# A change to a kernel

A Trainium2 kernel in raw Bass. Each change is traced through the code before it is run; then its result is given, and at the end why.

## The inputs

From the reference program:

~~~python
kernel_name = 'mk_decoder_preln_d1_seqx_r4_2e1123'
~~~

The reference program's inputs, by name, type and shape:

~~~text
x: float32 [32, 112, 256]
ctx_1024: float32 [32, 375, 256]
mask_BxSxS2_ik1: int32 [32, 112, 375]
L0_attn_norm1_w: float32 [256]
L0_attn_Wq: float32 [256, 256]
L0_attn_Wk: float32 [256, 256]
L0_attn_Wv: float32 [256, 256]
L0_attn_beta_w: float32 [256, 1]
L0_attn_beta_b: float32 [1]
L0_attn_Wo: float32 [256, 256]
L0_attn_alpha_logit: float32 [256]
L0_attn_norm2_w: float32 [256]
L0_attn_w_gate: float32 [256, 512]
L0_attn_w_up: float32 [256, 512]
L0_attn_w_down: float32 [512, 256]
L0_xattn_wq: float32 [256, 256]
L0_xattn_wk: float32 [256, 256]
L0_xattn_wv: float32 [256, 256]
L0_xattn_w_out: float32 [256, 256]
L0_ffn_gate_w: float32 [6, 256]
L0_ffn_gate_b: float32 [6]
L0_ffn_ew1: float32 [6, 256, 256]
L0_ffn_ew2: float32 [6, 256, 256]
L0_ffn_ew3: float32 [6, 256, 256]
L0_ffn_fc1: float32 [256, 256]
L0_ffn_fc2: float32 [256, 256]
L0_ffn_fc3: float32 [256, 256]
~~~

## The kernel

This version passes the check below. Parts that the changes do not touch are left out, as marked.

~~~python
from contextlib import ExitStack
import numpy as np
import concourse.bass as bass
from concourse import mybir
ALU = mybir.AluOpType
ACT = mybir.ActivationFunctionType
F32 = mybir.dt.float32
F32R = mybir.dt.float32r
BF16 = mybir.dt.bfloat16
I32 = mybir.dt.int32
AX = mybir.AxisListType.X
P = 128
B, T, D = 32, 112, 256
S2 = 375
HEADS, HD = 16, 16
FF = 512
NE, EW = 6, 256
GB = 4
G = B // GB
GT = GB * T
DC = D // P
FC = FF // P
KC = 3
KP = S2 // KC
S2E = S2 + 1
LEVELS = (2, 4, 8, 16, 32, 64)
BIG = float(2 ** 40)
ROWS = 3 * HD
HPB = 4
LN_EPS, RMS_EPS = 1e-5, 1e-6
M_SLNEG, M_SUNEG, M_LE, M_B1, M_BT = 0, 1, 2, 3, 4
N_MASKS = 5 + len(LEVELS)
# ... lines 33 to 47 left out
def decoder_layer(nc, io, out):
    with ExitStack() as ctx:
        def sb_in(scope):
            return lambda name, shape, dt=F32: scope.enter_context(nc.sbuf_tensor(name, shape, dt))
        def sem(name):
            return ctx.enter_context(nc.semaphore(name))
        sb = sb_in(ctx)
        bank = [ctx.enter_context(nc.psum_tensor(f"bank{i}", [P, 512], F32)) for i in range(8)]
        x = sb("x_res", [T, B, D])
        ident = sb("ident_sb", [P, P])
        pcol = sb("pcol", [P, 4, DC])
# ... lines 59 to 62 left out
        xwq = sb("xwq_sb", [P, DC, D])
        xwk = sb("xwk_sb", [P, DC, D])
# ... lines 65 to 70 left out
        stats = sb("stats", [T, GB, 6])
        mv = sb("mv", [T, GB, 2])
        rs = sb("rs", [T, 2, GB])
# ... lines 74 to 134 left out
        with ExitStack() as scope:
# ... lines 136 to 145 left out
            hid3 = w3("hid3", [P, 2, DC, GT])
        apart = {nc.gpsimd.engine: sem("pool_waited"), nc.vector.engine: sem("dve_waited")}
        names = """x_in w_in1 w_in2 w_in3 c_in setup_pool setup_dve setup_act alpha_t alpha_d
            stat1 var1 rs1 xn1 h1 ht_ps1 ht_act1 ht_dve1 q_ps k_ps v_ps q_sb va_sb v_scan tanh_b ksq kscale_a kscale_b kscale_c kscale
            kt_sb kT_ps vt_ps kT_sb vt_sb gram_ps aq_ps negs cmask tri0a tri0 aT_sb
            xps xsb tps_t tps_tt tri_up triT_up y_ps y_sb oT_ps oT_a oT_d wo_ps x1_sb x1_sq rms_a rms x_plus h2_sb h2t_ps h2t_a h2t_d
            g_ps u_ps silu hid_sb down_ps x_mlp""".split()
        s = {n: sem(n) for n in names}
        s2 = {n: sem("c_" + n) for n in """ctx0 ctx1 ready flags stat rs h hT_ps hT_sb q_ps q_hi q_lo k_ps k_hi k_lo v_ps v_sb qst0 qst1 kst0 kst1
            max_ps smax mt_ps negm negm_in sc_ps exp pv_done pv_ps pv_sb ot_ps rden on onT_ps onT_sb wo_ps x_new""".split()}
        s3 = {n: sem("e_" + n) for n in """stat rs h ht_ps ht_a ht_d lg_ps logit ex den prob cmp rank sel wsum gate g_ps u_ps silu hid d_ps x_new x_out""".split()}
        block = ctx.enter_context(nc.Block())
        def cols(j, width=T):
            return slice(j * width, (j + 1) * width)
        def over_rows(mask):
            return masks[:, mask, :].unsqueeze(1).broadcast_to([T, GB, T])
        def wait_apart(eng, semaphore, value):
            eng.wait_ge(semaphore, value)
            eng.sem_inc(apart[eng.engine], 1)
        def loaded(pair):
            return pair * 48 + 48
        def stacked(pair):
            return pair * 96 + 96
        @block.sync
        def _(sp):
            for g in range(G):
                sp.dma_start(x[:, g * GB:(g + 1) * GB, :], io["x"][g * GB:(g + 1) * GB].rearrange("b t d -> t b d")).then_inc(s["x_in"], 16)
            for tile, name in ((wq, "L0_attn_Wq"), (wk, "L0_attn_Wk"), (wv, "L0_attn_Wv"), (wo, "L0_attn_Wo"),
                               (wgate, "L0_attn_w_gate"), (wup, "L0_attn_w_up"), (wdown, "L0_attn_w_down")):
                sp.dma_start(tile[:], io[name].rearrange("(c p) n -> p c n", p=P)).then_inc(s["w_in1"], 16)
            sp.dma_start(wbeta[:], io["L0_attn_beta_w"]).then_inc(s["w_in1"], 16)
            for tile, name in ((xwq, "xwq"), (xwk, "xwk"), (xwv, "xwv"), (xwo, "xwo")):
# ... lines 178 to 183 left out
            def load_context(pair, par):
                b = pair * 2 + par
                ready = s2["ctx0"] if par == 0 else s2["ctx1"]
                sp.dma_start(ctxT[:, par], io["ctxT"][bass.ds(b, 1)].rearrange("a (c p) k -> p (a c) k", p=P)).then_inc(ready, 16)
                sp.dma_start(maskq[:, par, :], io["mask"][bass.ds(b, 1)].rearrange("a q k -> (a q) k")).then_inc(ready, 16)
                sp.dma_start(maskk[:, par], io["maskT"][bass.ds(b, 1)].rearrange("a (c p) q -> p (a c) q", p=KP)).then_inc(ready, 16)
            def spread_heads(pair, par):
                b = pair * 2 + par
                for tile, src, r, ready, done, n in ((qst, qhi, 0, "q_hi", "qst", T), (qst, qhi, 1, "q_hi", "qst", T), (qst, qlo, 2, "q_lo", "qst", T),
                                                  (kst, khi, 0, "k_hi", "kst", S2), (kst, klo, 1, "k_lo", "kst", S2), (kst, khi, 2, "k_hi", "kst", S2)):
                    sp.wait_ge(s2[ready], b + 1)
                    for m in range(DC):
                        dst = tile[par][r * HD:(r + 1) * HD, cols(m, HEADS // DC), 0:n]
                        sp.dma_start(dst.bitcast(F32), src[:, m].bitcast(F32)).then_inc(s2[f"{done}{par}"], 16)
            def spread_max(pair, par):
                b = pair * 2 + par
                sp.wait_ge(s2["negm"], b + 1)
                sp.dma_start(qst[par][ROWS:ROWS + 1].bitcast(F32), negm[:].bitcast(F32)).then_inc(s2["negm_in"], 16)
            load_context(0, 0)
            load_context(0, 1)
            sp.wait_ge(s2["ready"], 1)
            spread_heads(0, 0)
            with sp.Fori(0, B // 2 - 1) as pair:
                b = pair * 2
                for par in range(2):
                    spread_max(pair, par)
                    spread_heads(pair + par, 1 - par)
                    sp.wait_ge(s2["v_ps"], b + par + 1)
                    sp.wait_ge(s2["flags"], b + par + 1)
                    load_context(pair + 1, par)
            spread_max(B // 2 - 1, 0)
            spread_heads(B // 2 - 1, 1)
            spread_max(B // 2 - 1, 1)
            with sp.Fori(0, G) as g:
                sp.wait_ge(s3["x_new"], (g + 1) * (NE + 1))
                sp.dma_start(out[bass.ds(g * GB, GB)].rearrange("b t d -> t b d"), x[:, bass.ds(g * GB, GB), :]).then_inc(s3["x_out"], 16)
            sp.wait_ge(s3["x_out"], 16 * G)
        @block.gpsimd
        def _(pool):
            pool.dma_start(ident[:], io["ident"]).then_inc(s["c_in"], 16)
            pool.dma_start(masks[:], io["masks"]).then_inc(s["c_in"], 16)
            pool.dma_start(keep[:], io["keep"]).then_inc(s["c_in"], 16)
            for n, name in enumerate(("L0_attn_norm1_w", "L0_attn_norm2_w", "L0_attn_alpha_logit")):
                pool.dma_start(pcol[:, n, :], io[name]).then_inc(s["c_in"], 16)
            pool.dma_start(betab[:, 0:1], io["L0_attn_beta_b"].partition_broadcast(T)).then_inc(s["c_in"], 16)
            pool.dma_start(gateb[:], io["L0_ffn_gate_b"].partition_broadcast(T)).then_inc(s["c_in"], 16)
            nc.gpsimd.memset(half[:, 0, :], -0.5)
            nc.gpsimd.memset(half[:, 1, :], 0.5).then_inc(s["setup_pool"], 1)
            pool.wait_ge(s["setup_pool"], 1)
            with pool.Fori(0, G) as g:
                pool.wait_ge(s["var1"], g + 1)
# ... lines 235 to 249 left out
                nc.gpsimd.tensor_scalar(small[:, 5], small[:, 5], 1.0 / D, RMS_EPS, ALU.mult, ALU.add).then_inc(s["rms_a"], 1)
                pool.wait_ge(s["rms_a"], g + 1)
                nc.gpsimd.tensor_tensor(small[:, 5], small[:, 5], half[:, 0, :], op=ALU.pow).then_inc(s["rms"], 1)
                nc.gpsimd.tensor_tensor(x[:, bass.ds(g * GB, GB), :], x[:, bass.ds(g * GB, GB), :], x1[:], op=ALU.add).then_inc(s["x_plus"], 1)
            pool.wait_ge(s["x_mlp"], G)
            for i in range(2):
                nc.gpsimd.memset(kst[i][:].bitcast(F32), 1.0)
                nc.gpsimd.memset(vaug[i][:], 1.0)
            nc.gpsimd.tensor_scalar(negbig[:], ident[0:KP, 0:KP], -BIG, None, ALU.mult).then_inc(s2["ready"], 1)
            def mask_bias(pair, par):
                b = pair * 2 + par
                ready = s2["ctx0"] if par == 0 else s2["ctx1"]
                wait_apart(pool, ready, loaded(pair))
                nc.gpsimd.tensor_scalar(biasq[:, par, :], maskq[:, par, :], 1.0, -BIG, ALU.is_equal, ALU.mult)
                nc.gpsimd.tensor_scalar(flagk[:, par], maskk[:, par], 1.0, None, ALU.is_equal).then_inc(s2["flags"], 1)
            def rsqrt(b):
                pool.wait_ge(s2["stat"], b + 1)
                nc.gpsimd.tensor_tensor(rs[:, 0, 0:1], rs[:, 0, 0:1], half[:, 0, 0:1], op=ALU.pow).then_inc(s2["rs"], 1)
            rsqrt(0)
            mask_bias(0, 0)
            with pool.Fori(0, B // 2 - 1) as pair:
                b = pair * 2
                for par in range(2):
                    pool.wait_ge(s2["smax"], HEADS * (b + par) + 1)
                    mask_bias(pair + par, 1 - par)
                    rsqrt(b + par + 1)
            pool.wait_ge(s2["smax"], HEADS * (B - 2) + 1)
            mask_bias(B // 2 - 1, 1)
            rsqrt(B - 1)
            with pool.Fori(0, G) as g:
                pool.wait_ge(s3["stat"], g + 1)
                nc.gpsimd.tensor_tensor(rs[:, 0, :], rs[:, 0, :], half[:, 0, :], op=ALU.pow).then_inc(s3["rs"], 1)
        @block.tensor
        def _(pe):
            def transpose_in(src, b0, b1, done, last=True):
                for c in range(DC):
                    for j in range(GB):
                        mm = pe.transpose(bank[b0 if c == 0 else b1][:, cols(j)], src[:, j, cols(c, P)], ident[0:T, 0:T])
                mm.then_inc(done, 1)
# ... lines 289 to 386 left out
                mm.then_inc(s["down_ps"], 1)
            pe.wait_ge(s["w_in2"], 16 * 4)
            pe.nop().then_inc(s2["pv_done"], 2)
            def project(pair, par):
                b = pair * 2 + par
                ready = s2["ctx0"] if par == 0 else s2["ctx1"]
                pe.wait_ge(ready, loaded(pair))
                if not (isinstance(b, int) and b == 0):
                    pe.wait_ge(s2["smax"], b * HEADS)
                for m in range(DC):
                    for c in range(DC):
                        mm = pe.matmul(bank[4 + m][:, 0:S2], xwk[:, c, cols(m, P)], ctxT[:, par, c], start=c == 0, stop=c == DC - 1)
                mm.then_inc(s2["k_ps"], 1)
                pe.wait_ge(s2["h"], b + 1)
                for c in range(DC):
                    mm = pe.transpose(bank[7][:, cols(c)], h2[:, cols(c, P)], ident[0:T, 0:T])
                mm.then_inc(s2["hT_ps"], 1)
                pe.wait_ge(s2["hT_sb"], b + 1)
                for m in range(DC):
                    for c in range(DC):
                        mm = pe.matmul(bank[7][:, 2 * T + m * T:2 * T + (m + 1) * T], xwq[:, c, cols(m, P)], h2T[:, c], start=c == 0, stop=c == DC - 1)
                mm.then_inc(s2["q_ps"], 1)
                pe.wait_ge(s2["k_lo"], b + 1)
                for c3 in range(KC):
                    for c in range(DC):
                        mm = pe.matmul(bank[4 + c3 // 2][0:KP, cols(c3 % 2, D)], ctxT[:, par, c, cols(c3, KP)], xwv[:, c], start=c == 0, stop=c == DC - 1)
                mm.then_inc(s2["v_ps"], 1)
            def row_max(pair, par):
                b = pair * 2 + par
                pe.wait_ge(s2[f"qst{par}"], stacked(pair))
                pe.wait_ge(s2[f"kst{par}"], stacked(pair))
                pe.wait_ge(s2["v_sb"], b + 1)
                for hd in range(HEADS):
                    if hd >= 2:
                        pe.wait_ge(s2["smax"], HEADS * b + hd - 1)
                    pe.matmul(bank[4 + hd % 2][0:T, 0:S2E], qst[par][0:ROWS, hd], kst[par][0:ROWS, hd], start=True, stop=True).then_inc(s2["max_ps"], 1)
                pe.wait_ge(s2["smax"], HEADS * (b + 1))
                pe.wait_ge(s2["q_lo"], b + 1)
                pe.transpose(bank[7][0:HEADS, 0:T], smax[:], ident[0:T, 0:T]).then_inc(s2["mt_ps"], 1)
            def scores(pair, par, n):
                b = pair * 2 + par
                c3, hf = n // 2, n % 2
                if n == 0:
                    pe.wait_ge(s2["negm_in"], 16 * (b + 1))
                    pe.wait_ge(s2["flags"], b + 1)
                pe.wait_ge(s2["exp"], 6 * b + n + 1)
                for u in range(2):
                    bk = bank[2 * (n % 2) + u]
                    pe.matmul(bk[0:KP, 0:GT], negbig[:], flagk[:, par, c3, :].unsqueeze(1).broadcast_to([KP, HPB, T]), start=True, stop=False, skip_group_check=True)
                    for i in range(HPB):
                        hd = 8 * hf + HPB * u + i
                        mm = pe.matmul(bk[0:KP, cols(i)], kst[par][:, hd, cols(c3, KP)], qst[par][:, hd], start=False, stop=True, skip_group_check=True)
                mm.then_inc(s2["sc_ps"], 1)
            def weighted_values(pair, par, n):
                b = pair * 2 + par
                c3, hf = n // 2, n % 2
                pe.wait_ge(s2["exp"], 6 * b + n + 3)
                for i in range(2 * HPB):
                    hd = 8 * hf + i
                    row = 2 * HD * (hd % HPB)
                    mm = pe.matmul(bank[6][row:row + 2 * HD, cols(hd // HPB)], vaug[par][:, c3, hd], pr[n % 2][:, i],
                                   start=(c3 == 0 and hd < HPB), stop=(c3 == KC - 1), skip_group_check=True)
                mm.then_inc(s2["pv_done"], 1)
            def close_row(pair, par):
                b = pair * 2 + par
                pe.wait_ge(s2["pv_sb"], b + 1)
                for g4 in range(HPB):
                    mm = pe.transpose(bank[7][0:T, cols(g4, P)], pv[:, cols(g4)], ident[:])
                mm.then_inc(s2["ot_ps"], 1)
                pe.wait_ge(s2["on"], b + 1)
                for c in range(DC):
                    mm = pe.transpose(bank[7][:, cols(c)], on[:].rearrange("q h d -> q (h d)")[:, cols(c, P)], ident[0:T, 0:T])
                mm.then_inc(s2["onT_ps"], 1)
                pe.wait_ge(s2["onT_sb"], b + 1)
                for c in range(DC):
                    mm = pe.matmul(bank[7][0:T, 0:D], onT[:, c], xwo[:, c], start=c == 0, stop=c == DC - 1)
                mm.then_inc(s2["wo_ps"], 1)
            def attend(pair, par):
                b = pair * 2 + par
                row_max(pair, par)
                scores(pair, par, 0)
                for n in range(1, 6):
                    scores(pair, par, n)
                    weighted_values(pair, par, n - 1)
                weighted_values(pair, par, 5)
                close_row(pair, par)
            project(0, 0)
            with pe.Fori(0, B // 2 - 1) as pair:
                b = pair * 2
                for par in range(2):
                    attend(pair, par)
                    pe.wait_ge(s2["x_new"], b + par + 1)
                    project(pair + par, 1 - par)
            attend(B // 2 - 1, 0)
            pe.wait_ge(s2["x_new"], B - 1)
            project(B // 2 - 1, 1)
            attend(B // 2 - 1, 1)
            pe.wait_ge(s["w_in3"], 16 * (3 * (NE + 1) + 1))
            with pe.Fori(0, G) as g:
                pe.wait_ge(s3["h"], g + 1)
# ... lines 487 to 506 left out
                def contract(e):
                    pe.wait_ge(s3["hid"], DC * (NE + 1) * g + DC * (e + 1))
                    if e == 0:
                        pe.wait_ge(s3["logit"], g + 1)
                    if e >= 2:
                        pe.wait_ge(s3["x_new"], (NE + 1) * g + e - 1)
                    for j in range(GB):
                        for c in range(DC):
                            mm = pe.matmul(bank[2 * (e % 2) + j // 2][0:T, cols(j % 2, D)], hid3[:, e % 2, c, cols(j)], e2[:, e, c], start=c == 0, stop=c == DC - 1)
                    mm.then_inc(s3["d_ps"], 1)
# ... lines 517 to 522 left out
        def _(act):
# ... lines 524 to 528 left out
            with act.Fori(0, G) as g:
# ... lines 530 to 565 left out
                act.wait_ge(s["oT_ps"], g + 1)
                nc.scalar.copy(oT[:, 0], bank[6][:, 0:GT]).then_inc(s["oT_a"], 1)
                act.wait_ge(s["x1_sb"], g + 1)
                for j in range(GB):
                    last = nc.scalar.activation(kt[:, j], x1[:, j], ACT.Square, accum_out=small[:, 5, j:j + 1])
                last.then_inc(s["x1_sq"], 1)
                act.wait_ge(s["h2t_ps"], g + 1)
                nc.scalar.copy(hT[:, 0], bank[2][:, 0:GT]).then_inc(s["h2t_a"], 1)
                for m in range(FC):
                    act.wait_ge(s["g_ps"], FC * g + m + 1)
                    if m >= 2:
                        act.wait_ge(s["hid_sb"], FC * g + m - 1)
                    nc.scalar.activation(sg[:, m % 2], bank[4 + m % 2][:, 0:GT], ACT.Silu).then_inc(s["silu"], 1)
            def split_projections(pair, par):
                b = pair * 2 + par
                act.wait_ge(s2["k_ps"], b + 1)
                if not (isinstance(b, int) and b == 0):
                    act.wait_ge(s2[f"kst{1 - par}"], stacked(pair - 1 + par))
                    act.wait_ge(s2[f"qst{1 - par}"], stacked(pair - 1 + par))
                for m in range(DC):
                    last = nc.scalar.copy(khi[:, m], bank[4 + m][:, 0:S2])
                last.then_inc(s2["k_hi"], 1)
                act.wait_ge(s2["hT_ps"], b + 1)
                nc.scalar.copy(h2T[:], bank[7][:, 0:2 * T]).then_inc(s2["hT_sb"], 1)
                act.wait_ge(s2["q_ps"], b + 1)
                nc.scalar.copy(qhi[:], bank[7][:, 2 * T:4 * T]).then_inc(s2["q_hi"], 1)
                act.wait_ge(s2["v_ps"], b + 1)
                for c3 in range(KC):
                    last = nc.scalar.copy(vaug[par][:, c3, :, 0:HD], bank[4 + c3 // 2][0:KP, cols(c3 % 2, D)].rearrange("k (h d) -> k h d", d=HD))
                last.then_inc(s2["v_sb"], 1)
            def softmax_row(pair, par):
                b = pair * 2 + par
                act.wait_ge(s2["mt_ps"], b + 1)
                nc.scalar.mul(negm[:], bank[7][0:HEADS, 0:T], -1.0).then_inc(s2["negm"], 1)
                for n in range(6):
                    act.wait_ge(s2["sc_ps"], 6 * b + n + 1)
                    act.wait_ge(s2["pv_done"], 6 * b + n + 1)
                    for u in range(2):
                        last = nc.scalar.activation(pr[n % 2][:, HPB * u:HPB * (u + 1)], bank[2 * (n % 2) + u][0:KP, 0:GT], ACT.Exp, scale=1.0 / HD ** 0.5)
                    last.then_inc(s2["exp"], 1)
                act.wait_ge(s2["pv_done"], 6 * b + 8)
                nc.scalar.copy(pv[:], bank[6][:, 0:GT]).then_inc(s2["pv_sb"], 1)
                act.wait_ge(s2["onT_ps"], b + 1)
                nc.scalar.copy(onT[:], bank[7][:, 0:2 * T]).then_inc(s2["onT_sb"], 1)
            act.wait_ge(s2["ready"], 1)
            act.nop().then_inc(s2["exp"], 2)
            act.wait_ge(s["x_mlp"], G)
            split_projections(0, 0)
            with act.Fori(0, B // 2 - 1) as pair:
                b = pair * 2
                for par in range(2):
                    softmax_row(pair, par)
                    split_projections(pair + par, 1 - par)
            softmax_row(B // 2 - 1, 0)
            split_projections(B // 2 - 1, 1)
            softmax_row(B // 2 - 1, 1)
            with act.Fori(0, G) as g:
                act.wait_ge(s3["ht_ps"], g + 1)
                nc.scalar.copy(h3T[:, 0], bank[0][:, 0:GT]).then_inc(s3["ht_a"], 1)
                act.wait_ge(s3["logit"], g + 1)
                nc.scalar.activation(prob[:], logit[:], ACT.Exp, scale=-1.0).then_inc(s3["ex"], 1)
                for it in range(DC * (NE + 1)):
                    act.wait_ge(s3["g_ps"], DC * (NE + 1) * g + it + 1)
# ... lines 629 to 632 left out
        def _(dve):
# ... lines 634 to 650 left out
            def group_stats(g, done):
                for j in range(GB):
                    nc.vector.bn_stats(out=stats[:, j], in_=x[:, bass.ds(g * GB + j, 1), :].rearrange("t a d -> t (a d)")).then_inc(done, 1)
                wait_apart(dve, done, (GB + 1) * g + GB)
                for j in range(GB):
                    last = nc.vector.bn_aggr(out=mv[:, j], in_=stats[:, j])
                last.then_inc(done, 1)
                dve.wait_ge(done, (GB + 1) * (g + 1))
            with dve.Fori(0, G) as g:
# ... lines 660 to 691 left out
                NL = len(LEVELS)
# ... lines 693 to 729 left out
                dve.wait_ge(s["x_mlp"], g + 1)
            def x_row(b):
                return x[:, bass.ds(b, 1), :].rearrange("t a d -> t (a d)")
            def normalise(b):
                nc.vector.bn_stats(out=stats[:, 0], in_=x_row(b)).then_inc(s2["rden"], 1)
                wait_apart(dve, s2["rden"], 4 * b + 1)
                nc.vector.bn_aggr(out=mv[:, 0], in_=stats[:, 0]).then_inc(s2["rden"], 1)
                dve.wait_ge(s2["rden"], 4 * b + 2)
                nc.vector.tensor_scalar(rs[:, 0, 0:1], mv[:, 0, 1:2], LN_EPS, None, ALU.add).then_inc(s2["stat"], 1)
                dve.wait_ge(s2["rs"], b + 1)
                nc.vector.tensor_scalar(h2[:], x_row(b), mv[:, 0, 0:1], rs[:, 0, 0:1], ALU.subtract, ALU.mult).then_inc(s2["h"], 1)
            def split_projections_low(pair, par):
                b = pair * 2 + par
                dve.wait_ge(s2["k_hi"], b + 1)
                for m in range(DC):
                    last = nc.vector.tensor_tensor(klo[:, m], bank[4 + m][:, 0:S2], khi[:, m].bitcast(F32), op=ALU.subtract)
                last.then_inc(s2["k_lo"], 1)
                dve.wait_ge(s2["q_hi"], b + 1)
                nc.vector.tensor_tensor(qlo[:], bank[7][:, 2 * T:4 * T].rearrange("p (m q) -> p m q", m=DC), qhi[:].bitcast(F32), op=ALU.subtract).then_inc(s2["q_lo"], 1)
            def maxima(pair, par):
                b = pair * 2 + par
                dve.wait_ge(s2["flags"], b + 1)
                for hd in range(HEADS):
                    if hd >= 2:
                        dve.wait_ge(s2["smax"], HEADS * b + hd - 1)
                    wait_apart(dve, s2["max_ps"], HEADS * b + hd + 1)
                    nc.vector.tensor_tensor_reduce(out=junk[:, hd % 2, :], in0=bank[4 + hd % 2][0:T, 0:S2], in1=biasq[:, par, :], scale=1.0, scalar=-3e38,
                                                   op0=ALU.add, op1=ALU.max, accum_out=smax[:, hd:hd + 1]).then_inc(s2["smax"], 1)
            def finish_row(b):
                dve.wait_ge(s2["ot_ps"], b + 1)
                o = bank[7][0:T, :].rearrange("q (h d) -> q h d", h=HEADS)
                nc.vector.reciprocal(rden[:], o[:, :, HD:HD + 1]).then_inc(s2["rden"], 1)
                dve.wait_ge(s2["rden"], 4 * b + 3)
                nc.vector.tensor_tensor(on[:], o[:, :, 0:HD], rden[:].broadcast_to([T, HEADS, HD]), op=ALU.mult).then_inc(s2["on"], 1)
                dve.wait_ge(s2["wo_ps"], b + 1)
                nc.vector.tensor_tensor(x_row(b), x_row(b), bank[7][0:T, 0:D], op=ALU.add).then_inc(s2["x_new"], 1)
                nc.vector.memset(junk[:, 0, 0:1], 0.0).then_inc(s2["rden"], 1)
                dve.wait_ge(s2["rden"], 4 * b + 4)
            normalise(0)
            split_projections_low(0, 0)
            with dve.Fori(0, B // 2 - 1) as pair:
                b = pair * 2
                for par in range(2):
                    maxima(pair, par)
                    finish_row(b + par)
                    normalise(b + par + 1)
                    split_projections_low(pair + par, 1 - par)
            maxima(B // 2 - 1, 0)
            finish_row(B - 2)
            normalise(B - 1)
            split_projections_low(B // 2 - 1, 1)
            maxima(B // 2 - 1, 1)
            finish_row(B - 1)
            dve.wait_ge(s2["x_new"], B)
            with dve.Fori(0, G) as g:
                for j in range(GB):
                    nc.vector.bn_stats(out=stats[:, j], in_=x[:, bass.ds(g * GB + j, 1), :].rearrange("t a d -> t (a d)"))
                nc.vector.memset(junk[:, 0, 0:1], 0.0).then_inc(s3["den"], 1)
                wait_apart(dve, s3["den"], 3 * g + 1)
                for j in range(GB):
                    last = nc.vector.bn_aggr(out=mv[:, j], in_=stats[:, j])
                last.then_inc(s3["den"], 1)
                dve.wait_ge(s3["den"], 3 * g + 2)
                nc.vector.tensor_scalar(rs[:, 0, :], mv[:, :, 1], LN_EPS, None, ALU.add).then_inc(s3["stat"], 1)
                dve.wait_ge(s3["rs"], g + 1)
                for j in range(GB):
                    row = x[:, bass.ds(g * GB + j, 1), :].rearrange("t a d -> t (a d)")
# ... lines 797 to 826 left out
                def hidden(e):
                    for m in range(DC):
                        it = DC * e + m
                        dve.wait_ge(s3["silu"], DC * (NE + 1) * g + it + 1)
                        dve.wait_ge(s3["u_ps"], DC * (NE + 1) * g + it + 1)
                        if e >= 2 and m == 0:
                            dve.wait_ge(s3["d_ps"], (NE + 1) * g + e - 1)
                        nc.vector.tensor_tensor(hid3[:, e % 2, m], sg3[:, it % 2], bank[6 + it % 2][:, 0:GT], op=ALU.mult).then_inc(s3["hid"], 1)
                def accumulate(e):
                    dve.wait_ge(s3["d_ps"], (NE + 1) * g + e + 1)
                    if e > 0:
                        dve.wait_ge(s3["x_new"], (NE + 1) * g + e)
                    for j in range(GB):
                        row = x[:, bass.ds(g * GB + j, 1), :].rearrange("t a d -> t (a d)")
                        part = bank[2 * (e % 2) + j // 2][0:T, cols(j % 2, D)]
                        if e < NE:
                            last = nc.vector.scalar_tensor_tensor(out=row, in0=part, scalar=gate[:, j, e:e + 1], in1=row, op0=ALU.mult, op1=ALU.add)
                        else:
                            last = nc.vector.tensor_tensor(row, row, part, op=ALU.add)
                    last.then_inc(s3["x_new"], 1)
# ... lines 847 to 853 left out
def kernel(**inputs):
# ... lines 855 to 858 left out
    def split_heads(w):
        return np.ascontiguousarray(w.T.reshape(D, *heads_last).transpose(0, 1, 3, 2).reshape(D, D))
# ... lines 861 to 878 left out
    io = {n: nc.dram_tensor(f"in_{n}", a.shape, mybir.dt.from_np(a.dtype), kind="ExternalInput").ap() for n, a in arrays.items()}
    out = nc.dram_tensor("out", (B, T, D), F32, kind="ExternalOutput").ap()
# ... lines 881 to 884 left out
~~~

## The check

Each version is built for the chip and then run in the instruction-level simulator with its race detector on. The run must end, and the outputs must be finite and agree with the reference within bounds. A version can fail by a data race, a semaphore race, a deadlock, NaN or inf, wrong values, a read of memory that it has not written, or a refusal by the build. The simulator fills memory that was never written with NaN and refuses most reads of bytes that still belong to an earlier tile.

## Change 1, to the kernel above

~~~diff
--- before.py
+++ after.py
@@ -52,7 +52,8 @@
         def sem(name):
             return ctx.enter_context(nc.semaphore(name))
         sb = sb_in(ctx)
-        bank = [ctx.enter_context(nc.psum_tensor(f"bank{i}", [P, 512], F32)) for i in range(8)]
+        psum = ctx.enter_context(nc.psum_tensor("psum", [P, 8, 512], F32))
+        bank = [psum[:, i, :] for i in range(8)]
         x = sb("x_res", [T, B, D])
         ident = sb("ident_sb", [P, P])
         pcol = sb("pcol", [P, 4, DC])
@@ -151,7 +152,7 @@
             xps xsb tps_t tps_tt tri_up triT_up y_ps y_sb oT_ps oT_a oT_d wo_ps x1_sb x1_sq rms_a rms x_plus h2_sb h2t_ps h2t_a h2t_d
             g_ps u_ps silu hid_sb down_ps x_mlp""".split()
         s = {n: sem(n) for n in names}
-        s2 = {n: sem("c_" + n) for n in """ctx0 ctx1 ready flags stat rs h hT_ps hT_sb q_ps q_hi q_lo k_ps k_hi k_lo v_ps v_sb qst0 qst1 kst0 kst1
+        s2 = {n: sem("c_" + n) for n in """ctx0 ctx1 ready bn flags stat rs h hT_ps hT_sb q_ps q_hi q_lo k_ps k_hi k_lo v_ps v_sb qst0 qst1 kst0 kst1
             max_ps smax mt_ps negm negm_in sc_ps exp pv_done pv_ps pv_sb ot_ps rden on onT_ps onT_sb wo_ps x_new""".split()}
         s3 = {n: sem("e_" + n) for n in """stat rs h ht_ps ht_a ht_d lg_ps logit ex den prob cmp rank sel wsum gate g_ps u_ps silu hid d_ps x_new x_out""".split()}
         block = ctx.enter_context(nc.Block())
@@ -203,17 +204,28 @@
             load_context(0, 1)
             sp.wait_ge(s2["ready"], 1)
             spread_heads(0, 0)
-            with sp.Fori(0, B // 2 - 1) as pair:
-                b = pair * 2
+            def load_ahead(pair, par):
+                b = pair * 2 + par
+                sp.wait_ge(s2["v_ps"], b + 2)
+                sp.wait_ge(s2["flags"], b + 2)
+                load_context(pair + 1 + par, 1 - par)
+            sp.wait_ge(s2["v_ps"], 1)
+            sp.wait_ge(s2["flags"], 1)
+            load_context(1, 0)
+            spread_heads(0, 1)
+            spread_max(0, 0)
+            with sp.Fori(0, B // 2 - 2) as pair:
                 for par in range(2):
-                    spread_max(pair, par)
-                    spread_heads(pair + par, 1 - par)
-                    sp.wait_ge(s2["v_ps"], b + par + 1)
-                    sp.wait_ge(s2["flags"], b + par + 1)
-                    load_context(pair + 1, par)
-            spread_max(B // 2 - 1, 0)
-            spread_heads(B // 2 - 1, 1)
-            spread_max(B // 2 - 1, 1)
+                    load_ahead(pair, par)
+                    spread_max(pair + par, 1 - par)
+                    spread_heads(pair + 1, par)
+            last = B // 2 - 1
+            load_ahead(last - 1, 0)
+            spread_max(last - 1, 1)
+            spread_heads(last, 0)
+            spread_max(last, 0)
+            spread_heads(last, 1)
+            spread_max(last, 1)
             with sp.Fori(0, G) as g:
                 sp.wait_ge(s3["x_new"], (g + 1) * (NE + 1))
                 sp.dma_start(out[bass.ds(g * GB, GB)].rearrange("b t d -> t b d"), x[:, bass.ds(g * GB, GB), :]).then_inc(s3["x_out"], 16)
@@ -265,17 +277,19 @@
             def rsqrt(b):
                 pool.wait_ge(s2["stat"], b + 1)
                 nc.gpsimd.tensor_tensor(rs[:, 0, 0:1], rs[:, 0, 0:1], half[:, 0, 0:1], op=ALU.pow).then_inc(s2["rs"], 1)
-            rsqrt(0)
-            mask_bias(0, 0)
-            with pool.Fori(0, B // 2 - 1) as pair:
-                b = pair * 2
+            for par in range(2):
+                mask_bias(0, par)
+                rsqrt(par)
+            def two_ahead(pair, par):
+                b = pair * 2 + par
+                rsqrt(b + 2)
+                pool.wait_ge(s2["sc_ps"], 6 * (b + 1))
+                mask_bias(pair + 1, par)
+            with pool.Fori(0, B // 2 - 2) as pair:
                 for par in range(2):
-                    pool.wait_ge(s2["smax"], HEADS * (b + par) + 1)
-                    mask_bias(pair + par, 1 - par)
-                    rsqrt(b + par + 1)
-            pool.wait_ge(s2["smax"], HEADS * (B - 2) + 1)
-            mask_bias(B // 2 - 1, 1)
-            rsqrt(B - 1)
+                    two_ahead(pair, par)
+            for par in range(2):
+                two_ahead(B // 2 - 2, par)
             with pool.Fori(0, G) as g:
                 pool.wait_ge(s3["stat"], g + 1)
                 nc.gpsimd.tensor_tensor(rs[:, 0, :], rs[:, 0, :], half[:, 0, :], op=ALU.pow).then_inc(s3["rs"], 1)
@@ -387,41 +401,47 @@
                 mm.then_inc(s["down_ps"], 1)
             pe.wait_ge(s["w_in2"], 16 * 4)
             pe.nop().then_inc(s2["pv_done"], 2)
-            def project(pair, par):
-                b = pair * 2 + par
-                ready = s2["ctx0"] if par == 0 else s2["ctx1"]
-                pe.wait_ge(ready, loaded(pair))
-                if not (isinstance(b, int) and b == 0):
-                    pe.wait_ge(s2["smax"], b * HEADS)
-                for m in range(DC):
-                    for c in range(DC):
-                        mm = pe.matmul(bank[4 + m][:, 0:S2], xwk[:, c, cols(m, P)], ctxT[:, par, c], start=c == 0, stop=c == DC - 1)
-                mm.then_inc(s2["k_ps"], 1)
+            def project_k(pair, par, m):
+                b = pair * 2 + par
+                if m == 0:
+                    pe.wait_ge(s2["ctx0"] if par == 0 else s2["ctx1"], loaded(pair))
+                for c in range(DC):
+                    mm = pe.matmul(bank[4 + m][:, 0:S2], xwk[:, c, cols(m, P)], ctxT[:, par, c], start=c == 0, stop=c == DC - 1)
+                if m == DC - 1:
+                    mm.then_inc(s2["k_ps"], 1)
+            def transpose_h(pair, par):
+                b = pair * 2 + par
                 pe.wait_ge(s2["h"], b + 1)
                 for c in range(DC):
-                    mm = pe.transpose(bank[7][:, cols(c)], h2[:, cols(c, P)], ident[0:T, 0:T])
+                    mm = pe.transpose(bank[6][:, cols(c)], h2[:, cols(c, P)], ident[0:T, 0:T])
                 mm.then_inc(s2["hT_ps"], 1)
+            def project_q(pair, par):
+                b = pair * 2 + par
                 pe.wait_ge(s2["hT_sb"], b + 1)
                 for m in range(DC):
                     for c in range(DC):
-                        mm = pe.matmul(bank[7][:, 2 * T + m * T:2 * T + (m + 1) * T], xwq[:, c, cols(m, P)], h2T[:, c], start=c == 0, stop=c == DC - 1)
+                        mm = pe.matmul(bank[6][:, (DC + m) * T:(DC + m + 1) * T], xwq[:, c, cols(m, P)], h2T[:, c], start=c == 0, stop=c == DC - 1)
                 mm.then_inc(s2["q_ps"], 1)
+            def project_v(pair, par):
+                b = pair * 2 + par
                 pe.wait_ge(s2["k_lo"], b + 1)
                 for c3 in range(KC):
                     for c in range(DC):
                         mm = pe.matmul(bank[4 + c3 // 2][0:KP, cols(c3 % 2, D)], ctxT[:, par, c, cols(c3, KP)], xwv[:, c], start=c == 0, stop=c == DC - 1)
                 mm.then_inc(s2["v_ps"], 1)
-            def row_max(pair, par):
-                b = pair * 2 + par
-                pe.wait_ge(s2[f"qst{par}"], stacked(pair))
-                pe.wait_ge(s2[f"kst{par}"], stacked(pair))
-                pe.wait_ge(s2["v_sb"], b + 1)
-                for hd in range(HEADS):
+            def row_max(pair, par, heads):
+                b = pair * 2 + par
+                for hd in heads:
+                    if hd == 0:
+                        pe.wait_ge(s2[f"qst{par}"], stacked(pair))
+                        pe.wait_ge(s2[f"kst{par}"], stacked(pair))
+                        pe.wait_ge(s2["v_sb"], b + 1)
                     if hd >= 2:
                         pe.wait_ge(s2["smax"], HEADS * b + hd - 1)
                     pe.matmul(bank[4 + hd % 2][0:T, 0:S2E], qst[par][0:ROWS, hd], kst[par][0:ROWS, hd], start=True, stop=True).then_inc(s2["max_ps"], 1)
+            def transpose_max(pair, par):
+                b = pair * 2 + par
                 pe.wait_ge(s2["smax"], HEADS * (b + 1))
-                pe.wait_ge(s2["q_lo"], b + 1)
                 pe.transpose(bank[7][0:HEADS, 0:T], smax[:], ident[0:T, 0:T]).then_inc(s2["mt_ps"], 1)
             def scores(pair, par, n):
                 b = pair * 2 + par
@@ -440,6 +460,8 @@
             def weighted_values(pair, par, n):
                 b = pair * 2 + par
                 c3, hf = n // 2, n % 2
+                if n == 0 and not (isinstance(b, int) and b == B - 1):
+                    pe.wait_ge(s2["q_lo"], b + 2)
                 pe.wait_ge(s2["exp"], 6 * b + n + 3)
                 for i in range(2 * HPB):
                     hd = 8 * hf + i
@@ -447,40 +469,74 @@
                     mm = pe.matmul(bank[6][row:row + 2 * HD, cols(hd // HPB)], vaug[par][:, c3, hd], pr[n % 2][:, i],
                                    start=(c3 == 0 and hd < HPB), stop=(c3 == KC - 1), skip_group_check=True)
                 mm.then_inc(s2["pv_done"], 1)
-            def close_row(pair, par):
+            def transpose_o(pair, par):
                 b = pair * 2 + par
                 pe.wait_ge(s2["pv_sb"], b + 1)
+                if not (isinstance(b, int) and b == B - 1):
+                    pe.wait_ge(s2["negm"], b + 2)
                 for g4 in range(HPB):
                     mm = pe.transpose(bank[7][0:T, cols(g4, P)], pv[:, cols(g4)], ident[:])
                 mm.then_inc(s2["ot_ps"], 1)
+            def transpose_on(pair, par):
+                b = pair * 2 + par
                 pe.wait_ge(s2["on"], b + 1)
                 for c in range(DC):
                     mm = pe.transpose(bank[7][:, cols(c)], on[:].rearrange("q h d -> q (h d)")[:, cols(c, P)], ident[0:T, 0:T])
                 mm.then_inc(s2["onT_ps"], 1)
+            def project_out(pair, par):
+                b = pair * 2 + par
                 pe.wait_ge(s2["onT_sb"], b + 1)
                 for c in range(DC):
                     mm = pe.matmul(bank[7][0:T, 0:D], onT[:, c], xwo[:, c], start=c == 0, stop=c == DC - 1)
                 mm.then_inc(s2["wo_ps"], 1)
-            def attend(pair, par):
-                b = pair * 2 + par
-                row_max(pair, par)
+            def step(pair, par, ahead):
+                b = pair * 2 + par
+                nxt = (pair + par, 1 - par)
                 scores(pair, par, 0)
                 for n in range(1, 6):
                     scores(pair, par, n)
+                    if n >= 2 and ahead >= 1:
+                        row_max(*nxt, range(4 * (n - 2), 4 * (n - 2) + 2))
                     weighted_values(pair, par, n - 1)
+                    if n >= 2 and ahead >= 1:
+                        row_max(*nxt, range(4 * (n - 2) + 2, 4 * (n - 2) + 4))
                 weighted_values(pair, par, 5)
-                close_row(pair, par)
-            project(0, 0)
-            with pe.Fori(0, B // 2 - 1) as pair:
-                b = pair * 2
+                if ahead >= 2:
+                    pe.wait_ge(s2["smax"], HEADS * (b + 2))
+                    project_k(pair + 1, par, 0)
+                if ahead >= 1:
+                    if not (isinstance(b, int) and b == 0):
+                        pe.wait_ge(s2["x_new"], b)
+                    transpose_max(*nxt)
+                if ahead >= 2:
+                    project_k(pair + 1, par, 1)
+                transpose_o(pair, par)
+                if ahead >= 2:
+                    transpose_h(pair + 1, par)
+                    project_q(pair + 1, par)
+                transpose_on(pair, par)
+                if ahead >= 2:
+                    project_v(pair + 1, par)
+                project_out(pair, par)
+            for par in range(2):
+                if par == 1:
+                    pe.wait_ge(s2["v_sb"], 1)
+                    pe.wait_ge(s2["q_lo"], 1)
+                project_k(0, par, 0)
+                project_k(0, par, 1)
+                transpose_h(0, par)
+                project_q(0, par)
+                project_v(0, par)
+            pe.wait_ge(s2["v_sb"], 2)
+            row_max(0, 0, range(HEADS))
+            transpose_max(0, 0)
+            step(0, 0, 2)
+            step(0, 1, 2)
+            with pe.Fori(1, B // 2 - 1) as pair:
                 for par in range(2):
-                    attend(pair, par)
-                    pe.wait_ge(s2["x_new"], b + par + 1)
-                    project(pair + par, 1 - par)
-            attend(B // 2 - 1, 0)
-            pe.wait_ge(s2["x_new"], B - 1)
-            project(B // 2 - 1, 1)
-            attend(B // 2 - 1, 1)
+                    step(pair, par, 2)
+            step(B // 2 - 1, 0, 1)
+            step(B // 2 - 1, 1, 0)
             pe.wait_ge(s["w_in3"], 16 * (3 * (NE + 1) + 1))
             with pe.Fori(0, G) as g:
                 pe.wait_ge(s3["h"], g + 1)
@@ -576,49 +632,58 @@
                     if m >= 2:
                         act.wait_ge(s["hid_sb"], FC * g + m - 1)
                     nc.scalar.activation(sg[:, m % 2], bank[4 + m % 2][:, 0:GT], ACT.Silu).then_inc(s["silu"], 1)
-            def split_projections(pair, par):
-                b = pair * 2 + par
-                act.wait_ge(s2["k_ps"], b + 1)
-                if not (isinstance(b, int) and b == 0):
-                    act.wait_ge(s2[f"kst{1 - par}"], stacked(pair - 1 + par))
-                    act.wait_ge(s2[f"qst{1 - par}"], stacked(pair - 1 + par))
-                for m in range(DC):
-                    last = nc.scalar.copy(khi[:, m], bank[4 + m][:, 0:S2])
-                last.then_inc(s2["k_hi"], 1)
-                act.wait_ge(s2["hT_ps"], b + 1)
-                nc.scalar.copy(h2T[:], bank[7][:, 0:2 * T]).then_inc(s2["hT_sb"], 1)
-                act.wait_ge(s2["q_ps"], b + 1)
-                nc.scalar.copy(qhi[:], bank[7][:, 2 * T:4 * T]).then_inc(s2["q_hi"], 1)
-                act.wait_ge(s2["v_ps"], b + 1)
-                for c3 in range(KC):
-                    last = nc.scalar.copy(vaug[par][:, c3, :, 0:HD], bank[4 + c3 // 2][0:KP, cols(c3 % 2, D)].rearrange("k (h d) -> k h d", d=HD))
-                last.then_inc(s2["v_sb"], 1)
-            def softmax_row(pair, par):
+            def split_projections(pair, par, part):
+                b = pair * 2 + par
+                if part == "k":
+                    act.wait_ge(s2["k_ps"], b + 1)
+                    if not (isinstance(b, int) and b == 0):
+                        act.wait_ge(s2[f"kst{1 - par}"], stacked(pair - 1 + par))
+                        act.wait_ge(s2[f"qst{1 - par}"], stacked(pair - 1 + par))
+                    for m in range(DC):
+                        last = nc.scalar.copy(khi[:, m], bank[4 + m][:, 0:S2])
+                    last.then_inc(s2["k_hi"], 1)
+                    act.wait_ge(s2["hT_ps"], b + 1)
+                    nc.scalar.copy(h2T[:], bank[6][:, 0:2 * T]).then_inc(s2["hT_sb"], 1)
+                    act.wait_ge(s2["q_ps"], b + 1)
+                    nc.scalar.copy(qhi[:], bank[6][:, 2 * T:4 * T]).then_inc(s2["q_hi"], 1)
+                else:
+                    act.wait_ge(s2["v_ps"], b + 1)
+                    for c3 in range(KC):
+                        last = nc.scalar.copy(vaug[par][:, c3, :, 0:HD], bank[4 + c3 // 2][0:KP, cols(c3 % 2, D)].rearrange("k (h d) -> k h d", d=HD))
+                    last.then_inc(s2["v_sb"], 1)
+            def negate_max(pair, par):
                 b = pair * 2 + par
                 act.wait_ge(s2["mt_ps"], b + 1)
                 nc.scalar.mul(negm[:], bank[7][0:HEADS, 0:T], -1.0).then_inc(s2["negm"], 1)
+            def step(pair, par, ahead):
+                b = pair * 2 + par
                 for n in range(6):
                     act.wait_ge(s2["sc_ps"], 6 * b + n + 1)
                     act.wait_ge(s2["pv_done"], 6 * b + n + 1)
-                    for u in range(2):
-                        last = nc.scalar.activation(pr[n % 2][:, HPB * u:HPB * (u + 1)], bank[2 * (n % 2) + u][0:KP, 0:GT], ACT.Exp, scale=1.0 / HD ** 0.5)
-                    last.then_inc(s2["exp"], 1)
+                    nc.scalar.activation(pr[n % 2][:].rearrange("k (u i) q -> k u (i q)", u=2), psum[0:KP, 2 * (n % 2):2 * (n % 2) + 2, 0:GT], ACT.Exp,
+                                         scale=1.0 / HD ** 0.5).then_inc(s2["exp"], 1)
                 act.wait_ge(s2["pv_done"], 6 * b + 8)
                 nc.scalar.copy(pv[:], bank[6][:, 0:GT]).then_inc(s2["pv_sb"], 1)
+                if ahead >= 1:
+                    negate_max(pair + par, 1 - par)
+                if ahead >= 2:
+                    split_projections(pair + 1, par, "k")
                 act.wait_ge(s2["onT_ps"], b + 1)
                 nc.scalar.copy(onT[:], bank[7][:, 0:2 * T]).then_inc(s2["onT_sb"], 1)
+                if ahead >= 2:
+                    split_projections(pair + 1, par, "v")
             act.wait_ge(s2["ready"], 1)
             act.nop().then_inc(s2["exp"], 2)
             act.wait_ge(s["x_mlp"], G)
-            split_projections(0, 0)
+            for par in range(2):
+                split_projections(0, par, "k")
+                split_projections(0, par, "v")
+            negate_max(0, 0)
             with act.Fori(0, B // 2 - 1) as pair:
-                b = pair * 2
                 for par in range(2):
-                    softmax_row(pair, par)
-                    split_projections(pair + par, 1 - par)
-            softmax_row(B // 2 - 1, 0)
-            split_projections(B // 2 - 1, 1)
-            softmax_row(B // 2 - 1, 1)
+                    step(pair, par, 2)
+            step(B // 2 - 1, 0, 1)
+            step(B // 2 - 1, 1, 0)
             with act.Fori(0, G) as g:
                 act.wait_ge(s3["ht_ps"], g + 1)
                 nc.scalar.copy(h3T[:, 0], bank[0][:, 0:GT]).then_inc(s3["ht_a"], 1)
@@ -731,21 +796,25 @@
             def x_row(b):
                 return x[:, bass.ds(b, 1), :].rearrange("t a d -> t (a d)")
             def normalise(b):
-                nc.vector.bn_stats(out=stats[:, 0], in_=x_row(b)).then_inc(s2["rden"], 1)
-                wait_apart(dve, s2["rden"], 4 * b + 1)
-                nc.vector.bn_aggr(out=mv[:, 0], in_=stats[:, 0]).then_inc(s2["rden"], 1)
-                dve.wait_ge(s2["rden"], 4 * b + 2)
+                nc.vector.bn_stats(out=stats[:, 0], in_=x_row(b)).then_inc(s2["bn"], 1)
+                wait_apart(dve, s2["bn"], 2 * b + 1)
+                nc.vector.bn_aggr(out=mv[:, 0], in_=stats[:, 0]).then_inc(s2["bn"], 1)
+                dve.wait_ge(s2["bn"], 2 * b + 2)
                 nc.vector.tensor_scalar(rs[:, 0, 0:1], mv[:, 0, 1:2], LN_EPS, None, ALU.add).then_inc(s2["stat"], 1)
                 dve.wait_ge(s2["rs"], b + 1)
+                if not (isinstance(b, int) and b == 0):
+                    dve.wait_ge(s2["hT_ps"], b)
                 nc.vector.tensor_scalar(h2[:], x_row(b), mv[:, 0, 0:1], rs[:, 0, 0:1], ALU.subtract, ALU.mult).then_inc(s2["h"], 1)
-            def split_projections_low(pair, par):
+            def low_k(pair, par):
                 b = pair * 2 + par
                 dve.wait_ge(s2["k_hi"], b + 1)
                 for m in range(DC):
                     last = nc.vector.tensor_tensor(klo[:, m], bank[4 + m][:, 0:S2], khi[:, m].bitcast(F32), op=ALU.subtract)
                 last.then_inc(s2["k_lo"], 1)
+            def low_q(pair, par):
+                b = pair * 2 + par
                 dve.wait_ge(s2["q_hi"], b + 1)
-                nc.vector.tensor_tensor(qlo[:], bank[7][:, 2 * T:4 * T].rearrange("p (m q) -> p m q", m=DC), qhi[:].bitcast(F32), op=ALU.subtract).then_inc(s2["q_lo"], 1)
+                nc.vector.tensor_tensor(qlo[:], bank[6][:, 2 * T:4 * T].rearrange("p (m q) -> p m q", m=DC), qhi[:].bitcast(F32), op=ALU.subtract).then_inc(s2["q_lo"], 1)
             def maxima(pair, par):
                 b = pair * 2 + par
                 dve.wait_ge(s2["flags"], b + 1)
@@ -755,31 +824,36 @@
                     wait_apart(dve, s2["max_ps"], HEADS * b + hd + 1)
                     nc.vector.tensor_tensor_reduce(out=junk[:, hd % 2, :], in0=bank[4 + hd % 2][0:T, 0:S2], in1=biasq[:, par, :], scale=1.0, scalar=-3e38,
                                                    op0=ALU.add, op1=ALU.max, accum_out=smax[:, hd:hd + 1]).then_inc(s2["smax"], 1)
-            def finish_row(b):
+            def normalise_heads(b):
                 dve.wait_ge(s2["ot_ps"], b + 1)
                 o = bank[7][0:T, :].rearrange("q (h d) -> q h d", h=HEADS)
                 nc.vector.reciprocal(rden[:], o[:, :, HD:HD + 1]).then_inc(s2["rden"], 1)
-                dve.wait_ge(s2["rden"], 4 * b + 3)
+                dve.wait_ge(s2["rden"], b + 1)
                 nc.vector.tensor_tensor(on[:], o[:, :, 0:HD], rden[:].broadcast_to([T, HEADS, HD]), op=ALU.mult).then_inc(s2["on"], 1)
+            def add_row(b):
                 dve.wait_ge(s2["wo_ps"], b + 1)
                 nc.vector.tensor_tensor(x_row(b), x_row(b), bank[7][0:T, 0:D], op=ALU.add).then_inc(s2["x_new"], 1)
-                nc.vector.memset(junk[:, 0, 0:1], 0.0).then_inc(s2["rden"], 1)
-                dve.wait_ge(s2["rden"], 4 * b + 4)
-            normalise(0)
-            split_projections_low(0, 0)
+            def step(pair, par, ahead):
+                b = pair * 2 + par
+                if ahead >= 2:
+                    normalise(b + 2)
+                if ahead >= 1:
+                    maxima(pair + par, 1 - par)
+                normalise_heads(b)
+                if ahead >= 2:
+                    low_k(pair + 1, par)
+                    low_q(pair + 1, par)
+                add_row(b)
+            for par in range(2):
+                normalise(par)
+                low_k(0, par)
+                low_q(0, par)
+            maxima(0, 0)
             with dve.Fori(0, B // 2 - 1) as pair:
-                b = pair * 2
                 for par in range(2):
-                    maxima(pair, par)
-                    finish_row(b + par)
-                    normalise(b + par + 1)
-                    split_projections_low(pair + par, 1 - par)
-            maxima(B // 2 - 1, 0)
-            finish_row(B - 2)
-            normalise(B - 1)
-            split_projections_low(B // 2 - 1, 1)
-            maxima(B // 2 - 1, 1)
-            finish_row(B - 1)
+                    step(pair, par, 2)
+            step(B // 2 - 1, 0, 1)
+            step(B // 2 - 1, 1, 0)
             dve.wait_ge(s2["x_new"], B)
             with dve.Fori(0, G) as g:
                 for j in range(GB):
~~~

### Trace

1. The hunks, in order.
- `bank` becomes eight views `psum[:, i, :]` of one [128, 8, 512] F32 tensor.
- Semaphore `bn` is added.
- sync: context loads, head spreading and max spreading are reordered (`ctxT`, `maskq`, `maskk`, `qst`, `kst`).
- gpsimd: `two_ahead` replaces the smax-paced loop (`biasq`, `flagk`, `rs`).
- tensor: `project` is split into parts and h/q moves from bank 7 to bank 6. `row_max` of the next row goes inside the current row. `step(pair, par, ahead)` replaces `attend`.
- scalar: the projections split in two parts, and one Exp covers two banks.
- vector: `normalise` counts on `bn`, `rden` counts one per row, and the memset fence goes.

The shape constants and the earlier and expert phases are partly left out.

2. PSUM views. 8 × 512 × 4 bytes = 16 KiB, all of a partition. Slice `psum[:, i, :]` is 2 KiB, one bank. The Exp input `psum[0:KP, 2 * (n % 2):2 * (n % 2) + 2, 0:GT]` is [125, 2, 448], and `pr` [125, 8, 112] seen as [125, 2, 448] matches. ScalarE may read PSUM, and the Trainium skill's advanced-details page says one instruction may read several banks. Each matmul still writes one bank. Legal.

3. sync rows. `load_ahead(pair, par)` with b = 2·pair+par loads row 2(pair+1+par)+1−par = b+3. The prologue loads rows 0, 1, 2; the loop b = 0..27 loads 3..30; `load_ahead(last - 1, 0)` has b = 28 and loads 31. Row b+3 overwrites the slot of row b+1, and `v_ps` ≥ b+2 with `flags` ≥ b+2 says row b+1 was consumed. Heads run 0, 1, then 2..29, 30, 31; maxima 0, then 1..28, 29, 30, 31. Every row appears once.

4. Does spreading row b+2 overwrite `qst[par]` while row b's scores read it? It waits `q_hi` ≥ b+3, which follows `project_q(pair + 1, par)`, issued on TensorE after all six `scores` of row b; matmuls complete in order per the skill. `kst` waits `k_hi`, after `project_k(.., 1)`, also later. Closed.

5. gpsimd. `two_ahead` at b = 0 does `rsqrt(2)`, waits `sc_ps` ≥ 6, then rewrites `biasq[0]` and `flagk[0]`. Row 0's scores are all done at 6, and they required `negm_in`, hence row 0's maxima. At b = 29, `sc_ps` ≥ 180 and row 31 is prepared. Rows covered: 0, 1, then 2..31. `rs` counts follow `stat` by row.

6. Could the queues wait on each other? Take step 0. VectorE does `normalise(2)`: `rs` ≥ 3 comes from Pool after `stat` 3, and `hT_ps` ≥ 2 is from the prologue. `maxima` of row 1 needs `flags` 2 and `max_ps`, issued between the scores. TensorE's `transpose_max` gives `mt_ps` 2, so ACT negates; `transpose_o` needs `pv_sb` 1 and `negm` 2. `transpose_h` and `project_q` need `h` 3 and `hT_sb` 3; ACT's "k" part sits before its onT copy, in the same order. `project_v` needs `k_lo` 3, after VectorE's `normalise_heads(0)`, which needs only `ot_ps` 1. Middle steps shift these by one. In the tail, ahead = 1 then 0 drops the matching parts on all three engines. No cycle found.

7. Bank 6. `weighted_values` with n = 0 waits `q_lo` ≥ b+2, so row b+1's q, written during step b−1 (prologue for b = 0), has been read. `transpose_h` of row b+2 writes bank 6 after `transpose_o` waited `pv_sb` ≥ b+1. For b = 31 the `q_lo` wait is skipped, but step 30 already waited 32, and its `transpose_o` waited `pv_sb` 31. Closed.

8. Banks 4 and 5. `project_k(.., 0)` waits `smax` ≥ 16(b+2), covering row b+1's maxima; `project_v` waits `k_lo`; next `row_max` waits `v_sb`. In the prologue, `v_sb` 1 and then 2 do it. Closed.

9. Bank 7, by rows. Writers per step: `transpose_max` of row b+1, `transpose_o`, `transpose_on`, `project_out`. Readers: ACT `negm`, VectorE `normalise_heads`, ACT `onT`, VectorE `add_row`.
For b = 1..30, the reuse after the preceding row's `add_row` is guarded by `pe.wait_ge(s2["x_new"], b)`. It lies inside `if ahead >= 1:`. `transpose_o` then waits `negm` ≥ b+2. `transpose_on` waits `on`, and `project_out` waits `onT_sb`.

10. The last trip: `step(B // 2 - 1, 1, 0)`, b = 31, ahead = 0. Both ahead blocks fall away, and with them the `x_new` wait. `transpose_o` waits `pv_sb` ≥ 32 and skips the `negm` wait because b == B − 1. Its first writer of bank 7 is `pe.transpose(bank[7][0:T, cols(g4, P)], pv[:, cols(g4)], ident[:])`. Before that, step 30's `project_out` wrote bank 7, and VectorE reads it in `add_row(30)`: `bank[7][0:T, 0:D]`, incrementing `x_new` to 31.

11. Does any other chain order that read before the transpose? TensorE's waits in step 31 are `negm_in` ≥ 512, `flags` ≥ 32, `exp` and `pv_sb` ≥ 32. `negm_in` comes from `negate_max` of row 31, which ACT does in step 30 before its onT copy; its VectorE ancestor is `maxima` of row 31, ahead of `add_row(30)` in VectorE's order. `flags` 32 is Pool after `sc_ps` 180, older. `exp` and `pv_sb` are ACT answers to TensorE's scores and `pv_done`; ACT waits on no VectorE count after step 30's start. `on` ≥ 31 was met before `project_out(30)`. Thus `x_new` 31 reaches TensorE by nothing. The removed line `pe.wait_ge(s2["x_new"], B - 1)` formerly held it. The TensorE write and VectorE read share bank and partitions, and nothing orders them.

12. Remaining VectorE places. `bn` is 2b+1 and 2b+2 per row, matching two increments; `rden` is one per row. `h2` is held by `hT_ps` ≥ b. `junk` and `smax` reuse in the next row follows `max_ps`, which TensorE raises after `transpose_max` waited `smax`. `pv`, `onT`, `on` and `vaug[par]` are each rewritten only after a TensorE count that comes later in its order than their readers. Closed.

13. Weighing. One fault stands: the bank 7 write of row 31 against the read of row 30's output projection. On the usual timing six score groups lie between them, so values would likely come out right, but the ordering is missing on every schedule, and a detector that follows semaphores should report it. No deadlock or refusal comes earlier. The forecast is a data race near the end of the cross-attention phase.

Verdict before the run: it fails with a data race (chance of passing: 12 in 100).

### Result

The version failed with a data race.

~~~text
PsumBankConflict: PSUM bank conflict (core 0): PE WRITE(psum) and the earlier DVE READ(psum) both use PSUM bank 7, partitions 0-31, and nothing orders them: the earlier instruction is DVE instruction #1869 and engine PE is only synchronized with DVE instructions through #1868.
Prior Instruction I-3426 : DVE TensorTensor wait:S[c_wo_ps]>=31 out=[dt.float32@x_res_set+7680:[[8192, 112], [1, 256]]] in=[dt.float32@x_res_set+7680:[[8192, 112], [1, 256]], dt.float32@psum_set+3584:[[4096, 112], [1, 256]]] op=AluOpType.add  update:S[c_x_new]++1
Current Instruction I-2073 :  PE Matmult wait:S[c_pv_sb]>=32 out=[dt.float32@psum_set+3584:[[4096, 112], [1, 128]]] in=[dt.float32@ident_sb_set:[[128, 128], [1, 128]], dt.float32@pv_set:[[448, 128], [1, 112]]] start_tensor_calc=True stop_tensor_calc=True is_transpose=True tile_size=(128, 128) tile_position=(0, 0) 
~~~

## Trying a fix

Steps 10 and 11 found this: PE I-2073, waiting only `c_pv_sb` >= 32, is row 31's `transpose_o`; DVE I-3426 (#1869), updating `c_x_new`, is `add_row(30)`. PE is synchronized through #1868 only. A repair must make the `x_new` wait independent of `ahead`.

~~~diff
--- before.py
+++ after.py
@@ -505,7 +505,7 @@
                     pe.wait_ge(s2["smax"], HEADS * (b + 2))
                     project_k(pair + 1, par, 0)
+                if not (isinstance(b, int) and b == 0):
+                    pe.wait_ge(s2["x_new"], b)
                 if ahead >= 1:
-                    if not (isinstance(b, int) and b == 0):
-                        pe.wait_ge(s2["x_new"], b)
                     transpose_max(*nxt)
                 if ahead >= 2:
~~~

Row 31 now waits for `x_new` >= 31, which `add_row(30)` raises, before `transpose_o` writes bank 7. That add needs only `wo_ps` 31, issued in step 30, so no cycle arises. The later increment to 32 follows `wo_ps` 32, hence the wait. Rows 0 to 30 keep their order. The remaining risk is a fault in the expert phase, which the stopped run never reached; its code is barely touched. Chance of passing: 93 in 100.

The patched version passed the check.

The pass confirms that the missing wait was the fault in the cross-attention phase; the patched version was not run on a chip. The patch cures it: rows 1 to 30 keep their wait at the same point, and no overlap that was safe is lost. "must" is too strong: a wait for 31 in `transpose_o`, beside the skipped `negm` wait, would also do. "needs only `wo_ps` 31" leaves out `maxima` and `normalise_heads`, earlier in VectorE's order.

## Why change 1 failed

The rule is that a bank may be rewritten once an increment ordered after the completion of its last read has reached the writer, directly or through other engines. Before the change, `pe.wait_ge(s2["x_new"], B - 1)` ahead of the last `project` gave that order. The Trainium skill's PSUM page says a TensorE write and a VectorE read at once in one bank and quadrant raise an error.

On a chip (not run) six score groups lie between, so an overlap looks unlikely, though nothing forbids it.

The trace in hindsight. The forecast of the trace was right. Steps 9 to 11 decided it, and they hold: the message confirms the pair of instructions and the bank.

Step 2 takes `pr` as [125, 8, 112], though its declaration is not printed; the rearrange and the per-head reads imply it. Step 13's remark on usual timing is a guess that no run shows. The patched version differs only by moving this wait out of the `ahead` branch, and it passed, which supports the closings of steps 3 to 8 and 12 under this checker and says nothing of chip timing.

To carry over. When a software-pipelined step skips its look-ahead part on the last trip, list the waits that go with that part, and check whether a buffer reuse still performed there, such as a PSUM bank read by another engine, was ordered only by one of them.
